# A change to a kernel

A Trainium2 kernel in raw Bass. Each change is traced through the code before it is run; then its result is given, and at the end why.

## The inputs

From the reference program:

~~~python
kernel_name = 'mk_prb_d1_jaxref_r4_48e697'
_drawn_inputs = setup_inputs
def setup_inputs(seed: int=0):
    np.random.seed(seed)
    _w = jnp.asarray
    def _L0_attn_setup():
        import jax, jax.numpy as jnp
        import numpy as np
        B, N, D = (4, 1024, 256)
        H, F = (16, 128)
        HD = D // H
        key = jax.random.key(seed)
        k1, k2, k3, k4, k5 = jax.random.split(key, 5)
        x = jax.random.normal(k1, (B, N, D), dtype=jnp.float32)
        W_qkv = jax.random.normal(k2, (3 * D, D), dtype=jnp.float32) * np.sqrt(2.0 / D)
        proj = jax.random.normal(k3, (H, HD, F), dtype=jnp.float32) / np.sqrt(HD)
        W_out = jax.random.normal(k4, (D, D), dtype=jnp.float32) * np.sqrt(2.0 / D)
        b_out = jnp.zeros((D,), dtype=jnp.float32)
        return {'x': x, 'W_qkv': W_qkv, 'proj': proj, 'W_out': W_out, 'b_out': b_out}
    _L0_attn_in = _L0_attn_setup()
    def _L0_ffn_setup():
        import jax, jax.numpy as jnp
        import numpy as np
        from jax import lax
        D = 256
        H = 1024
        E = 8
        TOPK = 2
        key = jax.random.key(seed)
        ks = jax.random.split(key, 7)
        s = 0.02
        return {'x': jax.random.normal(ks[0], (2, 512, D), dtype=jnp.float32), 'W1': jax.random.normal(ks[1], (E, D, H), dtype=jnp.float32) * s, 'b1': jnp.zeros((E, H), dtype=jnp.float32), 'W2': jax.random.normal(ks[2], (E, H, D), dtype=jnp.float32) * s, 'b2': jnp.zeros((E, D), dtype=jnp.float32), 'Wr': jax.random.normal(ks[3], (D, E), dtype=jnp.float32) * s, 'br': jnp.zeros((E,), dtype=jnp.float32)}
    _L0_ffn_in = _L0_ffn_setup()
    _d = {'L0_attn_x': _L0_attn_in['x'], 'L0_attn_W_qkv': _L0_attn_in['W_qkv'], 'L0_attn_proj': _L0_attn_in['proj'], 'L0_attn_W_out': _L0_attn_in['W_out'], 'L0_attn_b_out': _L0_attn_in['b_out'], 'L0_ffn_W1': _L0_ffn_in['W1'], 'L0_ffn_b1': _L0_ffn_in['b1'], 'L0_ffn_W2': _L0_ffn_in['W2'], 'L0_ffn_b2': _L0_ffn_in['b2'], 'L0_ffn_Wr': _L0_ffn_in['Wr'], 'L0_ffn_br': _L0_ffn_in['br']}
    _x0 = _d['L0_attn_x']
    _d['L0_attn_x'] = jax.random.normal(jax.random.fold_in(jax.random.key(seed), 1), (8, 512, 256), dtype=_x0.dtype)
    del _x0
    return _d
def setup_inputs(seed=0):
    import zlib
    import numpy as np
    out = dict(_drawn_inputs(seed))
    spreads = {'L0_attn_b_out': (0.0, 0.1),
     'L0_ffn_b1': (0.0, 0.319),
     'L0_ffn_b2': (0.0, 0.1),
     'L0_ffn_br': (0.0, 0.1)}
    factors = {'L0_attn_proj': 3.951}
    for name, (base, spread) in spreads.items():
        noise = np.random.default_rng([zlib.crc32(name.encode()), seed]).standard_normal(out[name].shape)
        drawn = base * np.exp(spread * noise) if base else spread * noise
        out[name] = jnp.asarray(drawn.astype(out[name].dtype))
    for name, factor in factors.items():
        out[name] = (out[name] * factor).astype(out[name].dtype)
    return out
~~~

## The kernel

This version passes the check below. Parts that the changes do not touch are left out, as marked.

~~~python
import concourse.bass as bass
from concourse import mybir
F32 = mybir.dt.float32
F32R = mybir.dt.float32r
BF16 = mybir.dt.bfloat16
I32 = mybir.dt.int32
U32 = mybir.dt.uint32
ACT = mybir.ActivationFunctionType
ALU = mybir.AluOpType
AX_X = mybir.AxisListType.X
P = 128
NB, NTOK, D = 8, 512, 256
TOKENS = NB * NTOK
HEADS, HD, FEAT = 16, 16, 128
KT = D // P
NT = NTOK // P
E, HID = 8, 1024
MT = HID // P
T = 384
SUB = T // P
CAP = TOKENS + T
TT = -(-TOKENS // T)
FAR = 65536.0
THIRD = 21846
ROWW = 272
W_COL, TOK_COL = D, D + E
SKIP = E * CAP
EPS = 1e-5
QKVR = 3 * D + E
PAIRS = HEADS // 2
# ... lines 31 to 37 stand in the diff
def constants():
    import numpy as np
    c = np.zeros((P, C_END), np.float32)
    p = np.arange(P)
    c[:, C_ID:C_ID + P] = np.eye(P)
    c[:, C_TRI:C_TRI + P] = p[:, None] < p[None, :]
    c[:, C_SLOT:C_SLOT + NT * E] = np.tile(np.arange(E) * CAP - SKIP, NT)
    c[:, C_TOK:C_TOK + NB * NT] = (NT * p[:, None, None] + NTOK * np.arange(NB)[:, None] + np.arange(NT)).reshape(P, -1)
    c[:, C_PAD:C_PAD + SUB] = p[:, None] + P * np.arange(SUB) + TOKENS
    c[:, C_EPS] = 1e-8 * DOWN * (p % 32 >= HD)
    c[:, C_T:C_T + TT] = np.arange(TT)
    c[:, C_LIM:C_LIM + E] = np.arange(E) * CAP - 2 * P
    c[:, C_OFF:C_OFF + E * TT] = (np.arange(E)[:, None] * CAP + T * np.arange(TT)).reshape(-1)
    return c
def build(nc, x, w_in, proj, w_out, b_out, experts, b1, b2, br, consts, out):
    xg = nc.dram_tensor("xg", (E * CAP, ROWW), F32, kind="Internal").ap()
    x_rows = x.rearrange("b (p t) d -> b p t d", p=P)
    out_rows = out[0:TOKENS, :].rearrange("(b p t) d -> b p t d", t=NT, p=P)
    place = [nc.sbuf_base + 63 & ~63]
    def sb_at(name, shape, dt, offset):
        return nc.alloc_sbuf_tensor_at(name, shape, dt, offset=offset)
    def sb(name, shape, dt):
        n = 2 if dt == BF16 else 4
        for s in shape[1:]:
            n *= s
        at = place[0]
        place[0] += (n + 63) // 64 * 64
        assert place[0] <= nc.sbuf_usable_end, (name, place[0])
        return sb_at(name, shape, dt, at)
    cst = sb("cst", [P, C_END], F32)
    ident = cst[:, C_ID:C_ID + P]
    tri = sb("tri", [P, P], BF16)
    ones = sb("ones", [P, P], BF16)
    minus = sb("minus", [P, P], F32R)
    zrows = sb("zrows", [P, ROWW], F32)
    b1T = sb("b1T", [P, E * MT], F32)
    b2bc = sb("b2bc", [P, E * D], F32)
    counts = sb("counts", [P, 8, 16], F32)
    counts_i = sb("counts_i", [P, 4, 16], I32)
    tile_nums = sb("tile_nums", [P, E, 3], I32)
    first_row = sb("first_row", [P, E * TT], I32)
    short = sb("short", [P, E * TT], F32)
    r_wt = place[0]
    WTh = sb("WTh", [P, KT, QKVR], F32R)
    WTl = sb("WTl", [P, KT, QKVR], F32R)
    r_wo = place[0]
    WOh = sb("WOh", [P, KT, D], F32R)
    WOl = sb("WOl", [P, KT, D], F32R)
    stacked_proj = sb("stacked_proj", [P, HEADS, FEAT], F32R)
    br_bc = sb("br_bc", [P, E], F32)
    bo_bc = sb("bo_bc", [P, D], F32)
    r_xin = place[0]
    xin = sb("xin", [P, NT, D], F32)
    xres = sb("xres", [P, NT, D], F32)
    xn = sb("xn", [P, NT, D], F32)
    rows = sb("rows", [P, NT, ROWW], F32)
    stats = sb("stats", [P, NT, 6], F32)
    mv = sb("mv", [P, NT, 2], F32)
# ... lines 96 to 102 stand in the diff
    msk = sb("msk", [P, NT, E], F32)
    mskb = sb("mskb", [P, NT, E], BF16)
    dlt = sb("dlt", [P, NT, E], F32)
    ex = sb("ex", [P, NT, E], F32)
    exm = sb("exm", [P, NT, E], F32)
    esum = sb("esum", [P, NT], F32)
    erec = sb("erec", [P, NT], F32)
    cum = sb("cum", [P, NT + 1, E], F32)
    cumb = sb("cumb", [P, NT, E], BF16)
    totb = sb("totb", [P, E], BF16)
    slotf = sb("slotf", [P, 2, NT * E], F32)
    slots = sb("slots", [P, NT * E], U32)
    tie = sb("tie", [P, NT], BF16)
    ordered = slotf[:, 0, :].rearrange("p (n e) -> p n e", n=NT)
    tied, tied_i = counts[0:1, 7, 0:1], counts_i[0:1, 3, 15:16]
    e_ring = sb("e_ring", [P, 4, 512], F32)
    kv_sb = sb("kv_sb", [P, 512], F32)
    st_w = sb("st_w", [P, HEADS, 32], F32)
    rec = sb("rec", [P, NT, HEADS], F32)
    r_num = place[0]
    att_sb = sb("att_sb", [P, 4, 512], F32)
    at = sb("at", [P, NT, D], F32)
    ath = sb("ath", [P, 2, 512], F32R)
    atl = sb("atl", [P, 2, 512], F32R)
    o_sb = sb("o_sb", [P, NT, D], F32)
    r_qp = place[0]
    qp = sb("qp", [P, HEADS, 512], F32)
    r_kp = place[0]
    kp = sb("kp", [P, 2, 2048], F32)
    vext = sb("vext", [P, NT, HEADS, 32], F32)
    kdh = sb("kdh", [P, 2, 512], F32R)
    kdl = sb("kdl", [P, 2, 512], F32R)
    r_xt = place[0]
    xTh = sb("xTh", [P, KT, 512], F32R)
    xTl = sb("xTl", [P, KT, 512], F32R)
# ... lines 138 to 143 left out
    win = sb_at("win", [P, KT, QKVR], F32, r_qp)
    wout = sb_at("wout", [P, KT, D], F32, r_qp + 6208)
    praw = sb_at("praw", [P, HEADS, FEAT], F32, r_qp + 8256)
    phi = sb_at("phi", [P, HEADS, FEAT], F32R, r_qp + 16448)
# ... lines 148 to 151 left out
    gxh = sb_at("gxh", [P, KT, T], F32R, r_xt)
    gxl = sb_at("gxl", [P, KT, T], F32R, r_xt + 3 * KB)
    grow = sb_at("grow", [P, SUB, ROWW], F32, r_xin)
    gblk = sb_at("gblk", [P, T // 32, KT, 32], F32, r_xin)
    gtok = sb_at("gtok", [P, SUB, E + 8], F32, r_xin + 3 * KB)
    gx32 = sb_at("gx32", [P, T // 32, KT, 32], F32, r_xin + 8 * KB)
# ... lines 158 to 172 left out
        return nc.alloc_psum_tensor(name, [P, 512], F32)
    F = [bank(f"F{i}") for i in range(4)]
    WK = [bank(f"WK{i}") for i in range(2)]
    NUM, DEN = bank("NUM"), bank("DEN")
    T_BANK = [WK[0], NUM]
    QK_BANK = [NUM, WK[0], WK[1], WK[0]]
    V_BANK = [WK[1], NUM, DEN, NUM]
    KV, STATE, POS = DEN, WK[0], DEN
    ATT_BANK = [NUM, WK[0], WK[1], DEN]
    TOK_BANK = [WK[1], DEN, WK[0], NUM]
    AT_BANK = [WK[0], WK[1]]
    PROJ_BANK = [WK[1], NUM]
    ATT_LAST = [NUM, DEN, WK[0], WK[1]]
    PROJ_LAST = [WK[1], WK[0]]
    COUNT = NUM
    Y_BANK = [NUM, DEN, WK[0]]
    sem = nc.alloc_semaphore
    s_cst = sem("s_cst")
    s_w = sem("s_w")
    s_br = sem("s_br")
    s_b1 = sem("s_b1")
    s_wo = sem("s_wo")
    s_zero = sem("s_zero")
    s_one = sem("s_one")
    s_ones = sem("s_ones")
    s_praw = sem("s_praw")
    s_warm = sem("s_warm")
    s_unit = sem("s_unit")
    s_wTh = sem("s_wTh")
    s_setup = sem("s_setup")
# ... lines 203 to 208 stand in the diff
    qk_full = sem("qk_full")
    v_full = sem("v_full")
    pos_full = sem("pos_full")
    pos_read = sem("pos_read")
    state_full = sem("state_full")
    proj_full = sem("proj_full")
    f_full = sem("f_full")
    exp_done = sem("exp_done")
    feat = sem("feat")
    kv_done = sem("kv_done")
    kv_rdy = sem("kv_rdy")
    state_rdy = sem("state_rdy")
    attn_done = sem("attn_done")
    att_rdy = sem("att_rdy")
    tok_full = sem("tok_full")
    rec_rdy = sem("rec_rdy")
    at_rdy = sem("at_rdy")
    at_full = sem("at_full")
    ath_rdy = sem("ath_rdy")
    atl_rdy = sem("atl_rdy")
    xth_rdy = sem("xth_rdy")
    xtl_rdy = sem("xtl_rdy")
    qkh_rdy = sem("qkh_rdy")
    qkl_rdy = sem("qkl_rdy")
    qkr_full = sem("qkr_full")
    atr_full = sem("atr_full")
    sk_ld = sem("sk_ld")
    sq_ld = sem("sq_ld")
    lraw_rdy = sem("lraw_rdy")
    v_rdy = sem("v_rdy")
# ... lines 239 to 244 left out
    sent_more = sem("sent_more")
    xres_rdy = sem("xres_rdy")
    o_rdy = sem("o_rdy")
    row_st = sem("row_st")
    tot_rdy = sem("tot_rdy")
    route_rdy = sem("route_rdy")
    step = sem("step")
    b2_ld = sem("b2_ld")
    pad_st = sem("pad_st")
    trash_st = sem("trash_st")
    cnt_rdy = sem("cnt_rdy")
    raw_ld = sem("raw_ld")
    wh_rdy = sem("wh_rdy")
    w1_rdy = sem("w1_rdy")
    w1_ld = sem("w1_ld")
    b1_rdy = sem("b1_rdy")
    w_rdy = sem("w_rdy")
    grow_ld = sem("grow_ld")
    grow_free = sem("grow_free")
    gx_full = sem("gx_full")
    gx_turned = sem("gx_turned")
    gxh_rdy = sem("gxh_rdy")
    gxl_rdy = sem("gxl_rdy")
    h_full = sem("h_full")
    gelu = sem("gelu")
    hh_rdy = sem("hh_rdy")
    hl_rdy = sem("hl_rdy")
    y_full = sem("y_full")
    ytmp_rdy = sem("ytmp_rdy")
    y_rdy = sem("y_rdy")
    added = sem("added")
# ... lines 276 to 283 stand in the diff
    ROWS_INC = 16 * 5
    STACK_INC = 16 * 12
    SENT_INC = 16 * NT * 2
    MORE_INC = 16 * NT * (E - 2)
    def tile_of(e, t):
        return nc.s_assert_within(t + e * TT, 0, E * TT - 1,
                                  skip_runtime_bounds_check_because="an expert has at most TT tiles")
    def wait(eng, s, n):
        if not isinstance(n, int) or n > 0:
            eng.wait_ge(s, n)
    def place_of(pair):
        return 2 * (pair % 4) + pair // 4
    def stack(eng, dst, src, parts, done):
        for turn in range(len(parts)):
            for r in range(4):
                part = parts[(r + turn) % len(parts)]
                eng.dma_start(dst[32 * part:32 * part + 32, place_of(r):place_of(r) + 2, :].bitcast(F32),
                              src[32 * r:32 * r + 32, :, :].bitcast(F32)).then_inc(done, 16)
    def load_raw_on(eng):
        def load_raw(e):
            eng.dma_start(wraw[:, 0:2048], experts[e][:, 0:2048]).then_inc(raw_ld, 16)
            eng.dma_start(wraw[:, 2048:4096], experts[e][:, 2048:4096]).then_inc(raw_ld, 16)
        return load_raw
    block_ctx = nc.Block()
# ... lines 308 to 314 stand in the diff
        sp.dma_start(praw[SROWS - 1:SROWS, :, :], proj[SROWS - 1:SROWS]).then_inc(s_praw, 16)
        sp.dma_start(wout[:, :, :], w_out).then_inc(s_wo, 16)
        sp.dma_start(br_bc[:, :], br.partition_broadcast(P)).then_inc(s_br, 16)
        sp.wait_ge(s_one, 1)
        for stacked in (Sk, Sq):
            sp.dma_start(stacked[96:97, :, :].bitcast(F32),
                         atl[0:1, 0:1, :].bitcast(F32).to_broadcast([1, PAIRS, 512])).then_inc(s_ones, 16)
        sp.dma_start(b1T[:, :], b1).then_inc(s_b1, 16)
        sp.dma_start(bo_bc[:, :], b_out.partition_broadcast(P)).then_inc(xres_ld, 16)
        def load_x(b):
            wait(sp, xn_rdy, b)
            sp.dma_start(xin[:, :, :], x_rows[b]).then_inc(x_ld, 16)
        def load_xres(b):
            sp.wait_ge(o_rdy, 2 * b + 2)
            sp.dma_start(xres[:, :, :], x_rows[b]).then_inc(xres_ld, 16)
        def stack_k(b):
            sp.wait_ge(qkh_rdy, 4 * b + 2)
            wait(sp, f_full, 32 * b - 16)
            stack(sp, Sk, kdh, (0, 2), sk_ld)
            sp.wait_ge(qkl_rdy, 4 * b + 2)
            stack(sp, Sk, kdl, (1,), sk_ld)
        def stack_q(b):
            sp.wait_ge(qkh_rdy, 4 * b + 4)
            wait(sp, f_full, 32 * b)
            stack(sp, Sq, qdh, (0, 2), sq_ld)
            sp.wait_ge(qkl_rdy, 4 * b + 4)
            stack(sp, Sq, qdl, (1,), sq_ld)
        def store_o(b):
            sp.wait_ge(o_rdy, 2 * b + 4)
            sp.dma_start(out_rows[b], o_sb[:, :, :]).then_inc(row_st, 16)
        load_x(1)
# ... lines 346 to 371 left out
        def load_first_rows():
            sp.wait_ge(grow_free, 1)
            for s in range(SUB):
                for k in range(KT):
                    sp.dma_start(grow[:, s, k * P:(k + 1) * P].rearrange("p (i a) -> p i a", a=32),
                                 xg[s * P:(s + 1) * P, 0:D].rearrange("p (i k a) -> k p i a", k=KT, a=32)[k]).then_inc(grow_ld, 16)
# ... lines 378 to 424 left out
    def _(pe):
# ... lines 426 to 429 left out
        def tokens_T(b, k, bank=None):
            if k == 0:
                pe.wait_ge(xn_rdy, b + 1)
            for n in range(NT):
                last = nc.tensor.transpose((bank or T_BANK[k])[:, n * P:(n + 1) * P],
                                           xn[:, n, k * P:(k + 1) * P], ident)
            last.then_inc(xT_full, 1)
        def qk_group(b, i):
# ... lines 438 to 440 left out
            for k in range(KT):
                last = mm3(QK_BANK[i][:, :], WTh[:, k, col:col + P], WTl[:, k, col:col + P],
                           xTh[:, k, :], xTl[:, k, :], k == 0, k == KT - 1)
# ... lines 444 to 448 left out
        def v_logits(b, n):
            tok = slice(n * P, (n + 1) * P)
            for k in range(KT):
                last = mm3(V_BANK[n][:, 0:D + E], xTh[:, k, tok], xTl[:, k, tok],
                           WTh[:, k, 2 * D:QKVR], WTl[:, k, 2 * D:QKVR], k == 0, k == KT - 1)
# ... lines 454 to 460 left out
        def unit(b, u):
            wait(pe, feat, 32 * b + u - 3)
            if u < 16:
# ... lines 464 to 466 left out
                for s in range(2):
                    pr = 2 * c + s
                    last = nc.tensor.matmul(F[c][:, s * D:(s + 1) * D], Sk[0:SROWS, place_of(pr), n * P:(n + 1) * P],
                                            stacked_proj[0:SROWS, 2 * pr:2 * pr + 2, :], start=True, stop=True)
            else:
# ... lines 472 to 474 left out
                last = nc.tensor.matmul(F[h % 4][:, :], stacked_proj[0:SROWS, h, :], Sq[0:SROWS, place_of(h // 2), :],
# ... lines 476 to 485 left out
        def state_T(b):
            for c in range(4):
                last = nc.tensor.transpose(STATE[:, c * P:(c + 1) * P], kv_sb[:, c * P:(c + 1) * P], ident)
# ... lines 489 to 497 left out
        def to_tokens(b, n):
            if n == 0:
                pe.wait_ge(att_rdy, 4 * b + 4)
            for c in range(4):
                last = nc.tensor.transpose(TOK_BANK[n][:, c * P:(c + 1) * P], att_sb[:, c, n * P:(n + 1) * P], ident)
            last.then_inc(tok_full, 1)
        def to_heads(b, g):
            if g == 0:
                pe.wait_ge(at_rdy, 4 * b + 4)
            for n in range(NT):
                last = nc.tensor.matmul(AT_BANK[g][:, n * P:(n + 1) * P], at[:, n, g * P:(g + 1) * P], ident,
# ... lines 509 to 523 left out
        def first_rows_T():
            pe.wait_ge(grow_ld, FIRST_ROWS_INC)
            for k in range(KT):
                for s in range(SUB):
                    last = nc.tensor.transpose(WK[k][:, s * P:(s + 1) * P],
                                               grow[:, s, k * P:(k + 1) * P], ident)
            last.then_inc(gx_full, 1)
        def iteration(b, first=False):
            for u in range(32):
# ... lines 533 to 539 left out
                if u == 2:
                    if not first:
                        pe.wait_ge(att_rdy, 4 * b - 2)
                    tokens_T(b + 1, 0)
# ... lines 544 to 547 left out
                    tokens_T(b + 1, 1)
# ... lines 549 to 629 left out
        def final_iteration(b):
            for u in range(32):
# ... lines 632 to 656 left out
                    pe.wait_ge(pos_read, b + 2)
                    to_tokens(b - 1, 3)
                if u == 8:
                    pe.wait_ge(at_rdy, 4 * b - 2)
                    kv(b, 0)
                if u == 10:
                    to_heads(b - 1, 0)
                    to_heads(b - 1, 1)
                if u == 11:
                    kv(b, 1)
                if u == 12:
                    heads_rest(b - 1, 0)
                    heads_rest(b - 1, 1)
                if u == 14:
                    project(b - 1, 0)
                    project(b - 1, 1)
                if u == 15:
                    kv(b, 2)
                if u == 19:
                    kv(b, 3)
                if u == 22:
                    pe.wait_ge(kv_rdy, b + 1)
                    state_T(b)
                if u == 24:
                    pe.wait_ge(state_rdy, b + 1)
                    pe.wait_ge(o_rdy, 2 * b + 2)
                    attend(b, 0, ATT_LAST)
                if u == 27:
                    first_rows_T()
                if u == 28:
                    attend(b, 1, ATT_LAST)
# ... lines 688 to 693 stand in the diff
                                        start=first, stop=last)
            pe.wait_ge(xth_rdy, 1)
            for i in range(2):
                term(i, 0, WTh, xTh, first=True)
            pe.wait_ge(s_setup, 1)
            for i in range(2):
                term(i, 0, WTl, xTh)
            pe.wait_ge(xth_rdy, 2)
            for i in range(2):
                term(i, 1, WTh, xTh)
                term(i, 1, WTl, xTh)
            pe.wait_ge(xtl_rdy, 1)
            for i in range(2):
                term(i, 0, WTh, xTl)
            pe.wait_ge(xtl_rdy, 2)
            for i in range(2):
                term(i, 1, WTh, xTl, last=True).then_inc(qk_full, 1)
        pe.wait_ge(s_warm, 1)
        for _ in range(WARM):
# ... lines 713 to 720 stand in the diff
        pe.wait_ge(s_setup, 3)
        v_logits(0, 0)
        qk_rest(0, 1)
        pe.wait_ge(qkl_rdy, 1)
        v_logits(0, 1)
        v_logits(0, 2)
        pe.wait_ge(v_rdy, 2)
        v_logits(0, 3)
        pe.wait_ge(v_rdy, 1)
        qk_group(0, 2)
        qk_rest(0, 2)
        pe.wait_ge(qkl_rdy, 2)
        qk_group(0, 3)
        pe.wait_ge(v_rdy, NT)
        prefix(0)
        qk_rest(0, 3)
        pe.wait_ge(qkl_rdy, 4)
        pe.wait_ge(s_ones, 32)
        pe.wait_ge(s_stack, 1)
        iteration(0, first=True)
        with pe.Fori(1, NB - 1) as b:
            iteration(b)
        final_iteration(NB - 1)
        def ffn1(g, w, m, n=SUB):
            w1 = [t[w][:, 0:2048].rearrange("p (k h) -> p k h", k=KT) for t in (wh, wl)]
            hid = slice(m * P, (m + 1) * P)
            pe.wait_ge(gelu, MT * g + m + 1)
            for k in range(KT):
                last = mm3(F[m % 4][:, 0:n * P], w1[0][:, k, hid], w1[1][:, k, hid],
                           gxh[:, k, 0:n * P], gxl[:, k, 0:n * P], k == 0, k == KT - 1)
# ... lines 751 to 824 left out
    def _(act):
# ... lines 826 to 829 left out
        def projections_hi():
            act.wait_ge(s_praw, 32)
            A(phi[64:96, :, :], praw[64:96, :, :], ACT.Copy, scale=DOWN).then_inc(s_wTh, 1)
# ... lines 833 to 835 left out
        def tokens_hi(b, k, bank=None):
            act.wait_ge(xT_full, 2 * b + k + 1)
# ... lines 838 to 857 left out
        def exp(b, u):
            f = 32 * b + u
            act.wait_ge(f_full, f + 1)
            A(e_ring[:, u % 4, :], F[u % 4][:, :], ACT.Exp, bias=EXP_BIAS, scale=1.0 / DOWN).then_inc(exp_done, 1)
# ... lines 862 to 878 left out
        def first_rows_hi():
            act.wait_ge(gx_full, 1)
            for k in range(KT):
                A(gxh[:, k, :], WK[k][:, 0:T], ACT.Copy).then_inc(gxh_rdy, 1)
        def rows_hi(g):
            act.wait_ge(gx_turned, g)
            for k in range(KT):
# ... lines 886 to 963 left out
        A(minus[:, :], ident, ACT.Copy, scale=-1.0).then_inc(s_minus, 1)
        for k in range(KT):
            tokens_hi(0, k, F[k])
# ... lines 967 to 972 left out
        act.wait_ge(s_zero, 1)
# ... lines 974 to 985 left out
        def hidden(g, w, q):
            act.wait_ge(hl_rdy, 4 * g + q + 1)
            for m in (2 * q, 2 * q + 1):
                act.wait_ge(h_full, MT * g + m + 1)
                A(h32[:, m, :], F[m % 4][:, 0:T], ACT.Gelu, bias=b1c[:, w, m:m + 1]).then_inc(gelu, 1)
# ... lines 991 to 1034 left out
            raw_after(2)
        def first_tile_of(i):
            return act.value_load(counts_i[0:1, 1, bass.ds(i, 1)], min_val=0, max_val=E * TT)
        def expert(e, w, first, next_weights=True, request=None):
            tile(first, e, w, next_weights)
            end = first_tile_of(e + 1)
            if request is not None:
                raw_after(request)
            with act.If(first + 1 < end):
                with act.Fori(first + 1, end) as g:
                    tile(g, e, w)
            return end
        with act.Fori(0, E // 2 - 2) as i:
            end = expert(2 * i + 1, 1, first_tile_of(2 * i + 1), request=2 * i + 3)
            expert(2 * i + 2, 0, end, request=2 * i + 4)
        end = expert(E - 3, 1, first_tile_of(E - 3), request=E - 1)
        end = expert(E - 2, 0, end)
        expert(E - 1, 1, end, next_weights=False)
    @block.vector
    def _(dve):
        V = nc.vector
        chain = [0, 0]
        def link(ins):
            ins.then_inc(step, 1)
            chain[1] += 1
        def join():
            dve.wait_ge(step, chain[0] + chain[1])
        def f32(t):
            return t.bitcast(F32)
        V.memset(cum[:, :, :], 0.0)
        link(V.memset(zrows[:, :], 0.0))
# ... lines 1066 to 1072 stand in the diff
            V.tensor_tensor(WTl[:, :, lo:hi], win[:, :, lo:hi], f32(WTh[:, :, lo:hi]), ALU.subtract).then_inc(s_setup, 1)
        def order_and_pad():
            dve.wait_ge(s_cst, 16)
            V.tensor_copy(tri[:, :], cst[:, C_TRI:C_TRI + P])
            V.memset(zrows[:, TOK_COL:TOK_COL + 1], FAR)
        def stack_projections():
            dve.wait_ge(s_praw, 32)
            V.tensor_scalar(stacked_proj[0:64, :, :], praw[0:64, :, :], DOWN, None, ALU.mult)
        def stack_projections_lo():
            dve.wait_ge(s_wTh, 2)
            dve.wait_ge(s_unit, 1)
            V.scalar_tensor_tensor(stacked_proj[64:SROWS, :, :], praw[64:SROWS, :, :], DOWN, f32(phi[64:SROWS, :, :]),
                                   ALU.mult, ALU.subtract).then_inc(s_stack, 1)
        def weights_out_lo():
            dve.wait_ge(s_wTh, 3)
            V.tensor_tensor(WOl[:, :, :], wout[:, :, :], f32(WOh[:, :, :]), ALU.subtract)
        def norm_stats(b, lo, hi):
            dve.wait_ge(x_ld, 16 * b + 16)
            for n in range(lo, hi):
                last = V.bn_stats(stats[:, n, :], xin[:, n, :])
            link(last)
        def norm_var(b):
            for n in range(NT):
# ... lines 1096 to 1122 stand in the diff
            dve.wait_ge(xth_rdy, 2 * b + k + 1)
            V.tensor_tensor(xTl[:, k, :], (bank or T_BANK[k])[:, :], f32(xTh[:, k, :]), ALU.subtract).then_inc(xtl_rdy, 1)
        def route_top(b):
            dve.wait_ge(lraw_rdy, NT * b + NT)
            link(V.tensor_tensor(lg[:, :, :], lraw[:, :, :], br_bc[:, :].unsqueeze(1).to_broadcast([P, NT, E]), ALU.add))
            join()
            V.tensor_copy(cum[:, 0, :], cum[:, NT, :])
            for n in range(NT):
                last = V.max(top8[:, n, :], lg[:, n, :])
            link(last)
        def route_mask(b):
            join()
            V.tensor_tensor(dlt[:, :, :], lg[:, :, :], top8[:, :, 0:1].to_broadcast([P, NT, E]), ALU.subtract).then_inc(dlt_rdy, 1)
            link(V.tensor_tensor(msk[:, :, :], lg[:, :, :], top8[:, :, 1:2].to_broadcast([P, NT, E]), ALU.is_ge))
            join()
            V.tensor_copy(mskb[:, :, :], msk[:, :, :])
            V.tensor_tensor(tie[:, :], top8[:, :, 2], top8[:, :, 1], ALU.is_ge)
        def route_count(b):
            for n in range(NT):
                link(V.tensor_tensor(cum[:, n + 1, :], cum[:, n, :], msk[:, n, :], ALU.add))
                join()
            V.tensor_copy(cumb[:, :, :], cum[:, 0:NT, :]).then_inc(mask_rdy, 1)
        def route_weights(b):
            dve.wait_ge(ex_rdy, b + 1)
            link(V.tensor_tensor(exm[:, :, :], ex[:, :, :], msk[:, :, :], ALU.mult))
            join()
            link(V.tensor_reduce(esum[:, :], exm[:, :, :], AX_X, ALU.add))
            join()
            link(V.reciprocal(erec[:, :], esum[:, :]))
        def numbers_of(b):
            dve.wait_ge(pos_full, b + 1)
            V.tensor_tensor(slotf[:, 0, :], POS[:, 0:NT * E], cst[:, C_SLOT:C_SLOT + NT * E], ALU.add)
            V.tensor_reduce(tied, POS[0:1, NT * E:NT * E + NT], AX_X, ALU.add).then_inc(pos_read, 1)
            dve.wait_ge(pos_read, b + 1)
            join()
            link(V.scalar_tensor_tensor(slotf[:, 1, :], slotf[:, 0, :], -1.0, msk[:, :, :].rearrange("p n e -> p (n e)"),
                                        ALU.mult, ALU.mult))
        def slots_of(b):
            wait(dve, sent, SENT_INC * b)
            V.tensor_tensor(rows[:, :, W_COL:W_COL + E], exm[:, :, :],
                            erec[:, :].unsqueeze(2).to_broadcast([P, NT, E]), ALU.mult)
# ... lines 1164 to 1167 left out
            link(last)
            V.tensor_copy(rows[:, :, TOK_COL], cst[:, bass.ds(C_TOK + NT * b, NT)])
            join()
            V.tensor_scalar(slots[:, :], slotf[:, 0, :], -1.0, float(SKIP),
                            ALU.mult, ALU.add).then_inc(slot_rdy, 1)
        def features(b, u):
# ... lines 1174 to 1185 left out
            V.scalar_tensor_tensor(dst, F[u % 4][:, :], DOWN, e_ring[:, u % 4, :], ALU.max, ALU.min).then_inc(feat, 1)
# ... lines 1187 to 1190 left out
        def products(b, n):
            dve.wait_ge(rec_rdy, NT * b + n + 1)
            heads = TOK_BANK[n][:, :].rearrange("p (h c) -> p h c", c=32)
            V.tensor_tensor(at[:, n, :].rearrange("p (h d) -> p h d", d=HD), heads[:, :, 0:HD],
                            rec[:, n, :].unsqueeze(2).to_broadcast([P, HEADS, HD]), ALU.mult).then_inc(at_rdy, 1)
        def residual(b, i, banks=PROJ_BANK):
# ... lines 1197 to 1200 left out
            V.tensor_tensor(o_sb[:, 2 * i:2 * i + 2, :], banks[i][:, :].rearrange("p (n d) -> p n d", d=D),
                            xres[:, 2 * i:2 * i + 2, :], ALU.add).then_inc(o_rdy, 1)
        def first_rows_lo():
            for k in range(KT):
# ... lines 1205 to 1214 left out
        def rows_lo(g):
            for k in range(KT):
                dve.wait_ge(gxh_rdy, KT * g + k + 1)
# ... lines 1218 to 1223 left out
        def iteration(b, first=False, ahead=True):
            for u in range(32):
                if u == 0:
                    norm_rows(b + 1, 0, 4)
# ... lines 1228 to 1233 left out
                if ahead:
                    if u == 16:
                        norm_stats(b + 2, 0, 2)
                    if u == 17:
                        norm_stats(b + 2, 2, 4)
# ... lines 1239 to 1241 left out
                    for i in STEPS_AT.get(u, ()):
# ... lines 1243 to 1331 left out
        def row_counts():
# ... lines 1333 to 1336 left out
            link(V.tensor_scalar(counts_i[:, 1, 0:E], cnt, float(P - 1), None, ALU.add))
        def blocks_1():
            join()
            link(V.tensor_scalar(counts_i[:, 2, 0:E], counts_i[:, 1, 0:E], P.bit_length() - 1, None, ALU.logical_shift_right))
        def blocks_2():
            join()
            link(V.tensor_scalar(blocks_, counts_i[:, 2, 0:E], 2.0, None, ALU.max))
        def blocks_3():
            join()
            V.scalar_tensor_tensor(limit_, blocks_, float(P), cst[:, C_LIM:C_LIM + E], ALU.mult, ALU.add)
            link(V.tensor_scalar(counts_i[:, 1, 0:E], blocks_, 2.0, float(THIRD), ALU.add, ALU.mult))
        def blocks_4():
            join()
            link(V.tensor_scalar(counts_i[:, 2, 0:E], counts_i[:, 1, 0:E], 16, None, ALU.logical_shift_right))
            V.tensor_tensor(first_row[:, :].rearrange("p (e t) -> p e t", e=E), cst[:, C_OFF:C_OFF + E * TT].rearrange("p (e t) -> p e t", e=E),
                            limit_.unsqueeze(2).to_broadcast([P, E, TT]), ALU.min)
        def blocks_5():
            join()
            link(V.tensor_copy(tiles_, counts_i[:, 2, 0:E]))
        def first_tiles_of(e):
            join()
            if e == 1:
                V.scalar_tensor_tensor(full_, tiles_, -2.0, blocks_, ALU.mult, ALU.add)
            link(V.tensor_tensor(first_[:, e:e + 1], first_[:, e - 1:e], tiles_[:, e - 1:e], ALU.add))
        def short_blocks():
            join()
            V.tensor_tensor(short[:, :].rearrange("p (e t) -> p e t", e=E),
                            cst[:, C_T:C_T + TT].unsqueeze(1).to_broadcast([P, E, TT]),
                            full_.unsqueeze(2).to_broadcast([P, E, TT]), ALU.is_ge)
            link(V.tensor_tensor(limit_, first_[:, 0:E], full_, ALU.add))
        def tile_table():
            join()
            V.tensor_scalar(short[:, :], short[:, :], cst[:, C_PAD + SUB - 1:C_PAD + SUB], None, ALU.mult)
            V.tensor_copy(tile_nums[:, :, 0], first_[:, 0:E])
            V.tensor_scalar(tile_nums[:, :, 1], limit_, 1.0, None, ALU.max)
# ... lines 1372 to 1383 stand in the diff
            tokens_lo(0, k, F[k])
        weights_qkv_lo(0, D)
        weights_qkv_lo(2 * D, QKVR)
        stack_projections()
        stack_projections_lo()
        norm_stats(1, 0, NT)
        join()
        norm_var(1)
        for i in range(NORM_STEPS):
            norm_step(1, i)
        dve.wait_ge(s_br, 16)
        route_top(0)
        route_mask(0)
        route_count(0)
        route_weights(0)
        numbers_of(0)
        dve.wait_ge(s_zero, 2)
        slots_of(0)
        before = chain[1]
        chain[:] = before, 0
        iteration(0, first=True)
        batch_steps = chain[1]
        with dve.Fori(1, NB - 2) as b:
            chain[:] = before + b * batch_steps, 0
            iteration(b)
        assert chain[1] == batch_steps
        chain[:] = before + (NB - 2) * batch_steps, 0
        iteration(NB - 2, ahead=False)
        final_iteration(NB - 1)
        def hidden_lo(g, q):
            dve.wait_ge(hh_rdy, 4 * g + q + 1)
# ... lines 1415 to 1424 left out
        def biases(g, e):
            for s in range(SUB):
                last = V.tensor_scalar(ytmp[:, s, :], b2bc[:, bass.ds(e * D, D)], wcur[:, s, :], None, ALU.mult)
            last.then_inc(ytmp_rdy, 1)
            dve.wait_ge(ytmp_rdy, g + 1)
        def outputs(g, e, s):
            dve.wait_ge(y_full, SUB + SUB * g + s + 1)
            V.scalar_tensor_tensor(ysb[:, s, :], Y_BANK[s][:, 0:D], wcur[:, s, :], ytmp[:, s, :],
                                   ALU.mult, ALU.add).then_inc(y_rdy, 1)
# ... lines 1434 to 1473 left out
        outputs(0, 0, 2)
        weights_lo(1, 1, 3)
        def first_tile(e, w, next_weights=True):
            first = dve.value_load(counts_i[0:1, 1, bass.ds(e, 1)], min_val=0, max_val=E * TT)
            tile(first, e, 0, w, next_weights)
        def other_tiles(e, w):
            first = dve.value_load(counts_i[0:1, 1, bass.ds(e, 1)], min_val=0, max_val=E * TT)
            end = dve.value_load(counts_i[0:1, 1, bass.ds(e + 1, 1)], min_val=1, max_val=E * TT)
            with dve.If(first + 1 < end):
                with dve.Fori(first + 1, end) as g:
                    tile(g, e, g - first, w)
        with dve.Fori(0, E // 2 - 1) as i:
            other_tiles(2 * i, 0)
            first_tile(2 * i + 1, 1)
            other_tiles(2 * i + 1, 1)
            first_tile(2 * i + 2, 0)
        other_tiles(E - 2, 0)
        first_tile(E - 1, 1, next_weights=False)
        other_tiles(E - 1, 1)
    @block.gpsimd
    def _(pool):
        last_row = pool.to_reg(E * CAP - 1)
        last_token = pool.to_reg(TOKENS + T - 1)
        batches = pool.alloc_register("batches")
        pool.reg_mov(batches, 1)
        more_sent = pool.alloc_register("more_sent")
        pool.reg_mov(more_sent, MORE_INC)
        copies = pool.alloc_register("copies")
        pool.reg_mov(copies, 1)
        turn = pool.alloc_register("turn")
# ... lines 1504 to 1509 stand in the diff
                                    bo_bc[:, :].unsqueeze(1).to_broadcast([P, NT, D]), ALU.add).then_inc(xres_rdy, 1)
        def copy_rows(b):
            wait(pool, sent, SENT_INC * b)
            pool.wait_ge(xn_rdy, copies)
            pool.reg_add(copies, copies, 1)
            nc.gpsimd.tensor_copy(rows[:, :, 0:D], xn[:, :, :]).then_inc(rows_rdy, 1)
        def send(b):
            def send_block(n, r, done):
                k = n * E + r
                pool.indirect_dma_start(xg, bass.IndirectOffsetOnAxis(slots[:, k:k + 1], 0), rows[:, n, :], None,
                                        bounds_check=last_row, oob_is_err=False).then_inc(done, 16)
            pool.wait_ge(rows_rdy, b + 1)
            pool.wait_ge(slot_rdy, batches)
            pool.reg_add(batches, batches, 1)
            more = pool.value_load(tied_i, min_val=0, max_val=NTOK)
            with pool.If(more > 0):
                for n in range(NT):
                    for r in range(2, E):
                        send_block(n, r, sent_more)
                pool.wait_ge(sent_more, more_sent)
                pool.reg_add(more_sent, more_sent, MORE_INC)
            for n in range(NT):
                for r in range(2):
                    if isinstance(b, int):
                        pool.wait_ge(f_full, 32 * b + 1 + TURN * (2 * n + r))
                    else:
                        pool.wait_ge(f_full, turn)
                        pool.reg_add(turn, turn, TURN if n + r < NT else 32 - TURN * (2 * NT - 1))
                    send_block(n, r, sent)
        pool.wait_ge(qkh_rdy, 2)
        copy_rows(0)
        send(0)
        copy_rows(1)
        with pool.Fori(1, NB - 1) as b:
            send(b)
            add_bias(b - 1)
            copy_rows(b + 1)
        def split_weights(c):
            if c == 0:
                pool.wait_ge(w1_ld, 16)
                pool.wait_ge(kv_done, NT * NB)
            if c == PIECES // 2:
                pool.wait_ge(raw_ld, 16)
            cols = slice(c * PIECE, (c + 1) * PIECE)
            nc.gpsimd.tensor_copy(wh[0][:, cols], wraw[:, cols]).then_inc(wh_rdy, 1)
            pool.wait_ge(wh_rdy, c + 1)
            last = nc.gpsimd.tensor_tensor(wl[0][:, cols], wraw[:, cols], wh[0][:, cols].bitcast(F32), ALU.subtract)
            if c == PIECES // 2 - 1:
                last.then_inc(w1_rdy, 1)
            if c == PIECES - 1:
                last.then_inc(w_rdy, 1)
        send(NB - 1)
        add_bias(NB - 2)
        for c in range(PIECES):
            split_weights(c)
        add_bias(NB - 1)
        pool.wait_ge(route_rdy, 1)
        total = pool.value_load(counts_i[0:1, 1, E:E + 1], min_val=E, max_val=E * TT)
        pool.wait_ge(row_st, 16 * NB)
        pool.wait_ge(trash_st, 16)
        pool.sem_inc(sums, SUB)
        parts = pool.alloc_register("parts")
        pool.reg_mov(parts, SUB + 1)
        def add():
            for s in range(SUB):
                pool.wait_ge(y_rdy, parts)
                pool.reg_add(parts, parts, 1)
                pool.indirect_dma_start(out, bass.IndirectOffsetOnAxis(icur[:, s, :], 0), ysb[:, s, :], None,
                                        bounds_check=last_token, compute_op=ALU.add).then_inc(added, 16)
        add()
        with pool.Fori(1, total) as g:
            pool.wait_ge(added, 16 * SUB * g)
            pool.sem_inc(sums, SUB)
            add()
    block_ctx.__exit__(None, None, None)
def laid_out(x, W_qkv, proj, W_out, b_out, W1, b1, W2, b2, Wr, br):
# ... lines 1586 to 1588 left out
    stacked = np.zeros((SROWS, HEADS, FEAT), np.float32)
# ... lines 1590 to 1593 left out
    stacked[SROWS - 1] = 1.0
    def by_squares(m):
        return m.reshape(4, KT, 32, m.shape[-1]).transpose(0, 2, 1, 3)
# ... lines 1597 to 1615 left out
~~~

## The check

Each version is built for the chip and then run in the instruction-level simulator with its race detector on. The run must end, and the outputs must be finite and agree with the reference within bounds. A version can fail by a data race, a semaphore race, a deadlock, NaN or inf, wrong values, a read of memory that it has not written, or a refusal by the build. The simulator fills memory that was never written with NaN and refuses most reads of bytes that still belong to an earlier tile.

## Change 1, to the kernel above

~~~diff
--- before.py
+++ after.py
@@ -31,7 +31,7 @@
 DOWN = 2.0 ** -16
 EXP_BIAS = -1.0 - 16 * 0.6931471805599453
 SROWS = 97
-WARM = 28
+WARM = 24
 C_ID, C_TRI, C_SLOT, C_TOK, C_PAD, C_EPS = 0, 128, 256, 288, 320, 323
 C_T, C_LIM, C_OFF = 324, 336, 344
 C_END = C_OFF + E * TT
@@ -96,7 +96,6 @@
     var = sb("var", [P, NT], F32)
     rs = sb("rs", [P, 2, NT], F32)
     rtmp = sb("rtmp", [P, 2, NT], F32)
-    rbits = sb("rbits", [P, NT], I32)
     lraw = sb("lraw", [P, NT, E], F32)
     lg = sb("lg", [P, NT, E], F32)
     top8 = sb("top8", [P, NT, 8], F32)
@@ -203,6 +202,8 @@
     s_stack = sem("s_stack")
     s_minus = sem("s_minus")
     x_ld = sem("x_ld")
+    x_half = sem("x_half")
+    xn_first = sem("xn_first")
     xres_ld = sem("xres_ld")
     xn_rdy = sem("xn_rdy")
     xT_full = sem("xT_full")
@@ -276,8 +277,8 @@
     sums = sem("sums")
     all_added = sem("all_added")
     gx_cur = sem("gx_cur")
-    NORM_STEPS = 12
-    STEPS_AT = {19: (0, 1, 2), 21: (3,), 23: (4, 5, 6), 24: (7,), 25: (8,), 26: (9, 10), 29: (11,)}
+    NORM_STEPS, CUBE = 9, 0.375
+    STEPS_AT = {19: (0, 1), 21: (2,), 23: (3, 4), 24: (5,), 25: (6,), 26: (7,), 29: (8,)}
     PIECES, PIECE = 4, 1024
     TURN = 2
     FIRST_ROWS_INC = 16 * 7
@@ -308,7 +309,8 @@
     block = block_ctx.__enter__()
     @block.sync
     def _(sp):
-        sp.dma_start(xin[:, :, :], x_rows[0]).then_inc(x_ld, 16)
+        sp.dma_start(xin[:, 0:2, :], x_rows[0][:, 0:2, :]).then_inc(x_half, 16)
+        sp.dma_start(xin[:, 2:4, :], x_rows[0][:, 2:4, :]).then_inc(x_ld, 16)
         sp.dma_start(win[:, :, :], w_in).then_inc(s_w, 16)
         sp.dma_start(cst[:, :], consts).then_inc(s_cst, 16)
         sp.dma_start(praw[0:SROWS - 1, :, :], proj[0:SROWS - 1]).then_inc(s_praw, 16)
@@ -688,6 +690,13 @@
                 if u == 31:
                     pe.wait_ge(gxl_rdy, 1)
                     attend(b, 2, ATT_LAST)
+        def first_tokens_T():
+            for n in range(NT):
+                pe.wait_ge(xn_first, n + 1) if n < NT - 1 else pe.wait_ge(xn_rdy, 1)
+                for k in range(KT):
+                    last = nc.tensor.transpose(F[k][:, n * P:(n + 1) * P], xn[:, n, k * P:(k + 1) * P], ident)
+                    if n == NT - 1:
+                        last.then_inc(xT_full, 1)
         def first_k_groups():
             def term(i, k, w, t, first=False, last=False):
                 return nc.tensor.matmul(QK_BANK[i][:, :], w[:, k, D + i * P:D + i * P + P], t[:, k, :],
@@ -713,8 +722,7 @@
             nc.tensor.matmul(DEN[:, :], ones[:, :], ones[:, :].unsqueeze(1).to_broadcast([P, NT, P]),
                              start=True, stop=True)
         pe.wait_ge(s_cst, 16)
-        for k in range(KT):
-            tokens_T(0, k, F[k])
+        first_tokens_T()
         first_k_groups()
         pe.wait_ge(s_minus, 1)
         qk_rest(0, 0)
@@ -1066,7 +1074,6 @@
         V.memset(ones[:, :], 1.0).then_inc(s_warm, 1)
         V.memset(counts[:, :, :], 0.0)
         V.memset(atl[0:1, 0, :].bitcast(F32), 1.0).then_inc(s_one, 1)
-        V.memset(phi[96:SROWS, :, :].bitcast(F32), 0.0).then_inc(s_unit, 1)
         join()
         def weights_qkv_lo(lo, hi):
             dve.wait_ge(s_wTh, 1)
@@ -1096,27 +1103,35 @@
                 last = V.bn_aggr(mv[:, n, :], stats[:, n, :])
             link(last)
         def norm_step(b, i):
-            y, z = rs[:, (i // 3 - 1) % 2, :], rs[:, i // 3 % 2, :]
+            seed, cubic, root = rs[:, 1, :], rs[:, 0, :], rs[:, 1, :]
             join()
             if i == 0:
                 link(V.tensor_scalar(var[:, :], mv[:, :, 1], EPS, None, ALU.add))
             elif i == 1:
-                link(V.tensor_scalar(rbits[:, :], var[:, :].bitcast(I32), 1, None, ALU.logical_shift_right))
+                link(V.tensor_scalar(seed.bitcast(I32), var[:, :].bitcast(I32), -0.5, float(0x5F3759DF), ALU.mult, ALU.add))
             elif i == 2:
-                link(V.tensor_scalar(rs[:, 0, :].bitcast(I32), rbits[:, :], -1.0, float(0x5F3759DF), ALU.mult, ALU.add))
-            elif i % 3 == 0:
-                link(V.tensor_tensor(rtmp[:, 0, :], y, y, ALU.mult))
-            elif i % 3 == 1:
-                link(V.scalar_tensor_tensor(rtmp[:, 1, :], rtmp[:, 0, :], -0.5, var[:, :], ALU.mult, ALU.mult))
+                link(V.tensor_tensor(rtmp[:, 0, :], seed, seed, ALU.mult))
+            elif i == 3:
+                link(V.tensor_tensor(rtmp[:, 1, :], rtmp[:, 0, :], var[:, :], ALU.mult))
+            elif i == 4:
+                link(V.scalar_tensor_tensor(rtmp[:, 0, :], rtmp[:, 1, :], -10.0 / 3.0, rtmp[:, 1, :], ALU.add, ALU.mult))
+            elif i == 5:
+                link(V.scalar_tensor_tensor(cubic, rtmp[:, 0, :], 5.0, seed, ALU.add, ALU.mult))
+            elif i == 6:
+                link(V.tensor_tensor(rtmp[:, 0, :], cubic, cubic, ALU.mult))
+            elif i == 7:
+                link(V.scalar_tensor_tensor(rtmp[:, 1, :], rtmp[:, 0, :], -0.5 * CUBE ** 3, var[:, :], ALU.mult, ALU.mult))
             else:
-                link(V.scalar_tensor_tensor(z, rtmp[:, 1, :], 1.5, y, ALU.add, ALU.mult))
-        def norm_rows(b, lo, hi):
+                link(V.scalar_tensor_tensor(root, rtmp[:, 1, :], 1.5 * CUBE, cubic, ALU.add, ALU.mult))
+        def norm_rows(b, lo, hi, in_blocks=False):
             if lo == 0:
                 join()
                 wait(dve, rows_rdy, b)
             for n in range(lo, hi):
                 last = V.tensor_scalar(xn[:, n, :], xin[:, n, :], mv[:, n, 0:1], rs[:, 1, n:n + 1],
                                        ALU.subtract, ALU.mult)
+                if in_blocks and n < NT - 1:
+                    last.then_inc(xn_first, 1)
             if hi == NT:
                 last.then_inc(xn_rdy, 1)
         def tokens_lo(b, k, bank=None):
@@ -1372,12 +1387,15 @@
             V.tensor_copy(tile_nums[:, :, 2], first_[:, 1:E + 1])
             V.tensor_copy(counts_i[:, 1, 0:E + 1], first_[:, 0:E + 1]).then_inc(route_rdy, 1)
         dve.sem_inc(o_rdy, 2)
-        norm_stats(0, 0, NT)
+        dve.wait_ge(x_half, 16)
+        for n in range(2):
+            V.bn_stats(stats[:, n, :], xin[:, n, :])
+        norm_stats(0, 2, NT)
         join()
         norm_var(0)
         for i in range(NORM_STEPS):
             norm_step(0, i)
-        norm_rows(0, 0, NT)
+        norm_rows(0, 0, NT, in_blocks=True)
         weights_qkv_lo(D, 2 * D)
         order_and_pad()
         for k in range(KT):
@@ -1504,6 +1522,7 @@
         pool.reg_mov(turn, 33)
         nc.gpsimd.memset(vext[:, :, :, HD:32], 1.0).then_inc(s_zero, 1)
         nc.gpsimd.memset(rows[:, :, TOK_COL:ROWW], 0.0).then_inc(s_zero, 1)
+        nc.gpsimd.memset(phi[96:SROWS, :, :].bitcast(F32), 0.0).then_inc(s_unit, 1)
         def add_bias(b):
             pool.wait_ge(xres_ld, 16 * b + 32)
             nc.gpsimd.tensor_tensor(xres[:, :, :], xres[:, :, :],
~~~

### Trace

1. Hunks in order.
- `WARM` 28 to 24: trip count of the warm-up matmuls into `DEN`.
- `rbits` removed: later `sb` tiles sit 64 bytes lower.
- New semaphores `x_half`, `xn_first`.
- `NORM_STEPS` 12 to 9, `CUBE`, new `STEPS_AT`.
- First `xin` load split: blocks 0:2 on `x_half`, blocks 2:4 on `x_ld`.
- `first_tokens_T` added: transposes of `xn` into `F[0]`, `F[1]`; waits on `xn_first`, `xn_rdy`; increments `xT_full`.
- It replaces `tokens_T(0, k, F[k])`.
- Memset of `phi[96:97]` with `s_unit` removed from DVE.
- `norm_step` rewritten over `rs`, `rtmp`, `var`; `norm_rows` gains `in_blocks`.
- DVE prologue: `x_half` wait, two `bn_stats`, `norm_stats(0, 2, NT)`.
- The `phi` memset added on GpSimd.

2. `WARM`, `rbits`, semaphores. The warm-up matmuls have `start=True, stop=True` and no printed increment, so no count follows `WARM`. `sb` rounds sizes to 64 bytes, so alignment holds and SBUF use shrinks. No printed line names `rbits` afterwards. Two more semaphores leave the printed total near a hundred, below the 256 on the core, of which some are reserved.

3. Split load. Can a wait on `x_ld` be met by the wrong DMA? `x_ld` gets 16 from blocks 2:4, and `norm_stats(0, 2, NT)` waits `x_ld >= 16`. The next increment comes from `load_x(1)`, behind `wait(sp, xn_rdy, 1)`, which follows `norm_rows(0)` and so that wait. `norm_stats(1, ...)` waits for 32 and b = 7 for 128, as before. The `bn_stats` of blocks 0:2 come ahead of the `x_ld` wait, so blocks 0:2 need a wait of their own: `dve.wait_ge(x_half, 16)` stands before the first `bn_stats`, and `x_half` has a single DMA. Both halves are covered before any read.

4. Unlinked `bn_stats` for n = 0, 1. Are `stats[:, 0:2]` ordered before `bn_aggr`? The DVE stream is stats 0, 1, the `x_ld` wait, stats 2, 3 with `link(last)` on 3, then `join()`. The Trainium skill, PSUM — Partial Sum Buffer, gives the VectorE queue as strict FIFO, and warns that an increment on a sequencer-only instruction is no completion signal. Here the increment rides on the engine instruction `bn_stats` 3, which runs behind 0 to 2 in that FIFO, and `join()` waits for it. The prologue still links once for the statistics.

5. Counts on `step`. `link` and `join` count through `chain`; `before` and `batch_steps` are taken from it, so nine links in place of twelve carry through. `STEPS_AT` lists 0 to 8 once each, ascending over u = 19 to 29, all after the statistics at u = 16, 17. `norm_rows(b + 1, 0, 4)` opens with `join()`, covering step 8. Removing the memset drops no link: it incremented `s_unit`, and the `join()` after it waits on the `zrows` link.

6. Buffers in `norm_step`. Every step opens with `join()` and ends linked.
- 0 writes `var`. 1 reads `var`, writes `rs[:,1]`.
- 2 reads `rs[:,1]`, writes `rtmp[:,0]`. 3 writes `rtmp[:,1]`.
- 4 reads `rtmp[:,1]`, writes `rtmp[:,0]`. 5 reads `rtmp[:,0]`, `rs[:,1]`, writes `rs[:,0]`.
- 6 writes `rtmp[:,0]`, 7 `rtmp[:,1]`, 8 `rs[:,1]`, which `norm_rows` reads.

Each read follows a write under that name, and no output overlaps its own input. New hazard: step 1 overwrites `rs[:,1]`, read by the previous `norm_rows`. In the prologue `norm_stats(1, 0, NT)` links a later DVE instruction and `join()` follows; in the loop the statistics at u = 16, 17 do the same before u = 19. All operands are SBUF on partitions 0 to 127. The int32 input with float scalars is converted to fp32 by the ALU and the ops are arithmetic, `mult` and `add`.

7. Values. Step 1 computes 0x5F3759DF − 0.5·bits. For v = 1: bits 0x3F800000, half 0x1FC00000, difference 0x3F7759DF, y = 0.9662. Rounding near 2^30 costs about 128 units, a relative 1.5e-5 on a seed already 3.4 % off. Step 3 gives t = v·y² = 0.9335. Steps 4, 5 give c = (t² − 10t/3 + 5)·y, so 0.375·c = y·(15 − 10t + 3t²)/8, the third-order iteration. Numerically: 0.8715 − 3.1118 + 5 = 2.7597; times 0.9662 is 2.6664; times 0.375 is 0.99991. Steps 6 to 8 with z = 0.375·c: (−0.5·0.375³·c²·v + 1.5·0.375)·c = z·(1.5 − 0.5·z²·v), a Newton step. With d = 1 − t up to 0.07, the cubic error is about 5/16·d³ ≈ 1e-4, and Newton leaves 1.5·(1e-4)² ≈ 2e-8, under fp32 rounding. Rows of 256 normal draws have variance near 1, so nothing overflows.

8. `xn_first` and `first_tokens_T`. With `in_blocks`, n = 0, 1, 2 increment `xn_first` to 1, 2, 3; n = 3 increments only `xn_rdy`, so no instruction carries two increments. PE waits `xn_first >= 1, 2, 3`, then `xn_rdy >= 1`. All increments come from one FIFO engine, so each value names one writer. The loop calls use the default and never touch `xn_first`. Columns: n = 0 writes `F[k][:, 0:128]`, n = 3 `F[k][:, 384:512]`, inside one bank. `ident` is covered by `pe.wait_ge(s_cst, 16)`.

9. Bank conflict on `F[0]`, `F[1]`? PE order ends n = 3, k = 0 (`xT_full` = 1), then n = 3, k = 1 (= 2). The PSUM page cited in step 4 has matmuls starting and completing in program order, so value 1 covers all four writes to `F[0]`. `tokens_hi(0, 0)` waits `xT_full >= 1` and reads `F[0]` while PE may write `F[1]`, a different bank; `tokens_hi(0, 1)` waits for 2. The total is 2, as `2 * b + k + 1` expects for b = 1. The groups interleave over two banks, but these transposes accumulate nothing, so cleared written-bits cost nothing. `first_k_groups` waits on `xth_rdy` itself. No cycle arises: DVE's norm waits only on DMAs and, in `join()`, on its own earlier instructions.

10. The `phi` memset on GpSimd. It writes SBUF partition 96, one partition at a quadrant start, fp32 view; no PSUM operand. Bytes: `phi` starts at `r_qp + 16448`; `praw` spans 8256 to 8256 + 8192 = 16448, so the DMA targets are disjoint. ACT writes `phi[64:96]`, other partitions. The reader `stack_projections_lo` has `dve.wait_ge(s_unit, 1)` before reading `phi[64:SROWS]`, and this memset is the only printed increment. It precedes `pool.wait_ge(qkh_rdy, 2)`, so GpSimd issues it without waiting. Its neighbours write `vext` and `rows`, disjoint bytes, so the lack of ordering between Q7 cores has no effect. The later reuse by `qp` comes from DVE's `features`, issued after that `s_unit` wait; the `dst` lines are left out. `s_zero` counts are unchanged.

11. Weighing. No step reached a fault: semaphore counts agree, banks are separate, and the new root is accurate to fp32. The riskiest new access is PE reading `xn` block by block while DVE writes the next block, closed by `pe.wait_ge(xn_first, n + 1)`, and next the read of `xin[:, 0:2]`, closed by `dve.wait_ge(x_half, 16)`. The version is expected to pass.

Verdict before the run: it passes the check (chance of passing: 88 in 100).

### Result

The version failed with a data race.

~~~text
RaceCondition: Serialization hazard (Pool instruction with Q7 core 6 writing SBUF partitions 96-111 then Pool instruction with Q7 core 0 writing SBUF partitions 96-111): the earlier instruction is Pool instruction #6 and engine Pool is only synchronized with Pool instructions through #4 when the current instruction issues; two Q7 cores both reading, or both writing, the same 16 SBUF partitions at the same time can corrupt data and hang the Pool engine (seen on trn2 hardware). Make the Pool engine wait for the earlier instruction's completion before it issues the current one.
Earlier instruction:
I-7395 :  PL Memset out=[dt.float32@rows_71_set+264:[[1088, 128], [272, 4], [1, 8]]] mode=Const constant=0  update:S[s_zero]++1
Current instruction:
I-7396 :  PL Memset out=[dt.float32@phi_116_set+196608:[[2048, 1], [1, 2048]]] mode=Const constant=0  update:S[s_unit]++1
~~~

## Trying a fix

The message names two Pool writes on partitions 96-111: instruction #6, the memset of `rows[:, :, TOK_COL:ROWW]` over 128 partitions (core 6's share), then the memset of `phi[96:SROWS, :, :]`. A Pool operand's cores are counted from its start partition, so core 0 serves partition 96. The synchronized point is #4, and no wait separates the memsets. The added `phi` line sets it off; step 10 looked only at disjoint bytes. The reverse pair is exposed too: `copy_rows(0)` writes `rows` on partition 96 through core 6, and the printed waits before it, `qkh_rdy` and `xn_rdy`, are not shown to follow the `phi` memset. A repair that leaves this memset on GpSimd as it is must order `phi` against its Pool neighbours on both sides. Putting it first, followed by `pool.wait_ge(s_unit, 1)`, does that with one wait.

~~~diff
--- before.py
+++ after.py
@@ -1521,7 +1521,8 @@
         turn = pool.alloc_register("turn")
         pool.reg_mov(turn, 33)
+        nc.gpsimd.memset(phi[96:SROWS, :, :].bitcast(F32), 0.0).then_inc(s_unit, 1)
+        pool.wait_ge(s_unit, 1)
         nc.gpsimd.memset(vext[:, :, :, HD:32], 1.0).then_inc(s_zero, 1)
         nc.gpsimd.memset(rows[:, :, TOK_COL:ROWW], 0.0).then_inc(s_zero, 1)
-        nc.gpsimd.memset(phi[96:SROWS, :, :].bitcast(F32), 0.0).then_inc(s_unit, 1)
         def add_bias(b):
             pool.wait_ge(xres_ld, 16 * b + 32)
~~~

The `phi` memset becomes the first Pool memset, and every later Pool instruction issues after its completion. All later printed Pool compute operands start at partition 0, so each core keeps its own partitions. `s_unit` still rises once, `s_zero` still reaches 2, and the new wait depends only on a memset that waits for nothing, so no deadlock arises. The remaining risk is a second fault in the new normalization or the block transposes that this race hid. Chance of passing: 88 in 100.

The patched version passed the check.

The run confirms that ordering `phi` against its Pool neighbours clears the message; the patched version was not run on a chip. The patch cures the fault: `pool.wait_ge(s_unit, 1)` holds every later Pool instruction behind that memset. It gives up any overlap of that memset with the ones on `vext` and `rows`. No other printed place needs mending, and no run tested the change's other hunks alone.

## Why change 1 failed

The deciding rule comes from the message: two Q7 cores must not both read, or both write, the same 16 partitions at once, even at disjoint bytes; it says that this can corrupt data and hang the Pool engine, as seen on trn2. Before the change VectorE issued the `phi` memset, and the Pool memsets on `vext` and `rows` both span 128 partitions, so each core kept its own 16. The Trainium skill, GPSIMD Engine Reference, agrees that consecutive Pool instructions are no barrier between cores.

The trace in hindsight. Step 10 visited the place and closed it wrongly: "Its neighbours write `vext` and `rows`, disjoint bytes, so the lack of ordering between Q7 cores has no effect." It assumed that only overlapping bytes make a hazard, and never asked which core serves a one-partition instruction starting at partition 96. The sentence "GpSimd issues it without waiting" is true, and it states the missing order that the hazard needs. Step 11 then left this move out of its riskiest accesses, and its "No step reached a fault" and its expected pass were false. The other numbers recount correctly (16448, 0x3F7759DF, 2.7597, 0.99991), and the patched version keeps those hunks.

To carry over. When a change adds a GpSimd compute instruction with an operand whose start partition differs from those of other Pool compute instructions, work out which core serves each group of 16 partitions. Where different cores would both read, or both write, one group in two of these instructions, check that the later one issues only after the earlier has completed, whether the new one comes first or second. Disjoint bytes do not close that question.
